# A change to a kernel

A Trainium2 kernel in raw Bass. Each change is traced through the code before it is run; then its result is given, and at the end why.

## The kernel

This version passes the check below. Parts that the changes do not touch are left out, as marked.

~~~python
from contextlib import ExitStack
import numpy as np
import concourse.bass as bass
from concourse import mybir
F32 = mybir.dt.float32
F32R = mybir.dt.float32r
F16 = mybir.dt.float16
I32 = mybir.dt.int32
ALU = mybir.AluOpType
ACT = mybir.ActivationFunctionType
AX = mybir.AxisListType.X
P = 128
B, N, D = 32, 256, 256
T = B * N
TILES = T // P
DH = D // P
# ... lines 17 to 22 left out
TAPS = 7
# ... lines 24 to 26 left out
NH, NKV, HD = 16, 4, 64
GROUPS = TILES // 8
E, TOPK, NG, TG, FF, CAP = 64, 8, 8, 4, 128, 256
# ... lines 30 to 35 left out
CREDIT = 2
# ... lines 37 to 40 left out
class Chain:
    def __init__(self, eng, sem):
        self.eng, self.sem, self.n = eng, sem, 0
    def mark(self, ins):
        ins.then_inc(self.sem, 1)
        self.n += 1
        return self.n
    def reach(self, n):
        self.eng.wait_ge(self.sem, n)
    def link(self, ins):
        self.reach(self.mark(ins))
    def restart(self):
        self.reach(self.n)
        self.eng.sem_clear(self.sem)
# ... lines 55 to 91 left out
    before = (np.arange(NG)[None, :] < np.arange(NG)[:, None]).astype(float)
# ... lines 93 to 102 left out
def build(nc, d, out, sizes):
    ctx = ExitStack()
    with ctx:
        def sb(name, shape, dt=F32):
            return ctx.enter_context(nc.sbuf_tensor(name, shape, dt))
        def sem(name):
            return ctx.enter_context(nc.semaphore(name))
        k = Kept()
        k.dve_chain, k.act_chain, k.pool_chain = sem("dve_chain"), sem("act_chain"), sem("pool_chain")
        k.table = nc.dram_tensor("code_table", [CODES, 2 * D], F32)
        k.token_rows = nc.dram_tensor("token_rows", [T, XW], F32)
        k.z = sb("z", [P, TILES * D])
        k.const = sb("const", [P, sizes["c_f32"]])
        k.idft_high = sb("idft_high", [4 * HIGH, 2, 2, P])
        k.c16 = sb("c16", [P, sizes["c_f16"]], F16)
# ... lines 118 to 129 left out
        k.idx = sb("idx", [P, TILES], I32)
        k.alpha_raw = sb("alpha_raw", [P, 1])
# ... lines 132 to 145 stand in the diff
    def __init__(self, nc, tag):
        self.nc, self.tag, self.ctx = nc, tag, ExitStack()
    def __enter__(self):
        return self
    def __exit__(self, *a):
        return self.ctx.__exit__(*a)
    def sb(self, name, shape, dt=F32):
        return self.ctx.enter_context(self.nc.sbuf_tensor(f"{self.tag}_{name}", shape, dt))
    def bank(self, name, dt=F32):
        return self.ctx.enter_context(self.nc.psum_tensor(f"{self.tag}_ps_{name}", [P, 512], dt))
    def banks(self, name, n):
        return self.ctx.enter_context(self.nc.psum_tensor(f"{self.tag}_ps_{name}", [P, n, 512], F32))
    def sems(self, names):
        return [self.ctx.enter_context(self.nc.semaphore(f"{self.tag}_{n}")) for n in names.split()]
    def block(self):
        return self.ctx.enter_context(self.nc.Block())
def stage_a(nc, d, k):
    with Stage(nc, "a") as st:
        w1_loaded, w2_loaded, c_loaded = st.sems("w1_loaded w2_loaded c_loaded")
        codes_loaded = st.sems("codes0 codes1 codes2 codes3")
        row_stored = st.sems("row_stored0 row_stored1")
        stages = st.sems("up_done gelu_done down_done row_read var_ready rstd_ready row_ready")
        up_done, gelu_done, down_done, row_read, var_ready, rstd_ready, row_ready = stages
        up = [st.bank(f"up{i}") for i in range(2)]
        down = [st.bank(f"down{i}") for i in range(2)]
# ... lines 171 to 184 left out
        def _(sp):
            for s in stages:
                sp.sem_inc(s, CREDIT)
# ... lines 188 to 195 left out
            sp.dma_start(b2, d["tok_b2"].partition_broadcast(P)).then_inc(w2_loaded, 16)
            for g in range(1, 4):
                load_codes(g)
            sp.dma_start(k.const[:, :], d["c_f32"]).then_inc(c_loaded, 16)
            sp.dma_start(k.idft_high[:, :, :, :], d["c_high"].rearrange("p (a b c) -> p a b c", a=2, b=2)
                         ).then_inc(c_loaded, 16)
# ... lines 202 to 207 stand in the diff
                for r in range(4):
                    sp.wait_ge(row_ready, done(g * 4 + r))
                    sp.dma_start(k.table[bass.ds(g * 512 + r * P, P), :], rows[r % 2]).then_inc(row_stored[r % 2], 16)
# ... lines 211 to 213 left out
        def _(pe):
            def body(g):
                for h in range(HC):
                    pe.wait_ge(gelu_done, done(g * HC + (h - 2)))
                    for c in range(DH):
                        mm = nc.tensor.matmul(up[h % 2][:, :], w1[:, c, h * P:(h + 1) * P],
                                              codes_T[:, c, bass.ds(g * 512, 512)], start=c == 0, stop=c == DH - 1)
                    mm.then_inc(up_done, 1)
                for r in range(4):
                    if r == 0:
                        pe.wait_ge(gelu_done, done(g * HC + (HC - 1)))
                        pe.wait_ge(w2_loaded, 16 * 2)
                    pe.wait_ge(row_read, done(g * 4 + (r - 2)))
                    for h in range(HC):
                        mm = nc.tensor.matmul(down[r % 2][:, 0:D], hid[:, h, r * P:(r + 1) * P], w2[:, h, :],
# ... lines 229 to 238 left out
        def _(act):
            act.wait_ge(w1_loaded, 16 * 2)
            with act.Fori(0, 4) as g:
                for h in range(HC):
# ... lines 243 to 245 left out
                    nc.scalar.activation(hid[:, h, :], up[h % 2][:, :], ACT.Gelu_apprx_tanh,
                                         bias=b1[:, h:h + 1]).then_inc(gelu_done, 1)
            act.wait_ge(c_loaded, 16 * 5)
            nc.scalar.activation(k.alpha[:, 0:1], k.alpha_raw[:, :], ACT.Sigmoid)
        @block.gpsimd
        def _(pool):
            pool.wait_ge(c_loaded, 16 * 5)
            with pool.Fori(0, 8) as i:
                for par in range(2):
                    pool.wait_ge(var_ready, done(2 * i + par))
                    pool.sem_inc(k.pool_waited, 1)
                    nc.gpsimd.tensor_tensor(rstd[par], veps[par], k.cols[:, 4:5], ALU.pow).then_inc(rstd_ready, 1)
        @block.vector
        def _(dve):
            ch = Chain(dve, k.dve_chain)
            dve.wait_ge(w2_loaded, 16 * 2)
            with dve.Fori(0, 4) as g:
                for r in range(4):
# ... lines 264 to 266 left out
                    nc.vector.tensor_tensor(row[:, D:2 * D], down[r % 2][:, 0:D], b2, ALU.add).then_inc(row_read, 1)
# ... lines 268 to 273 left out
                                                    ALU.subtract, ALU.mult))
                    nc.vector.tensor_tensor(row[:, D:2 * D], row[:, 0:D], row[:, D:2 * D], ALU.add).then_inc(row_ready, 1)
# ... lines 276 to 291 stand in the diff
        conv = [st.sb(f"conv{i}", [P, DH, 2, 8, HIGH]) for i in range(2)]
        act_in = [st.sb(f"gelu{i}", [P, DH, 2, 2, 4 * HIGH]) for i in range(2)]
# ... lines 294 to 301 left out
        BATCHES, PAIRS = B, B // 2
        @block.sync
# ... lines 304 to 312 stand in the diff
                nc.gpsimd.tensor_copy(tile_idx[slot][:, :], k.idx[:, bass.ds(s * 2, 2)]).then_inc(idx_ready, 1)
                pool.wait_ge(idx_ready, s + 1)
                pool.sem_inc(k.pool_waited, 1)
                for t in range(2):
                    nc.gpsimd.indirect_dma_start(rows[slot][:, t, :], None, k.table[:, :],
                                                 bass.IndirectOffsetOnAxis(ap=tile_idx[slot][:, t:t + 1], axis=0),
                                                 bounds_check=CODES - 1).then_inc(rows_gathered[slot], 16)
            def z_add(s, c):
                pool.wait_ge(summed, done(s))
                pool.sem_inc(k.pool_waited, 1)
                nc.gpsimd.tensor_tensor(k.z[:, bass.ds(s * 2 * D, 2 * D)], k.z[:, bass.ds(s * 2 * D, 2 * D)],
                                        total[c % 4][:, :], ALU.add).then_inc(z_done, 1)
            def free_slot(s):
                pool.wait_ge(dft_done, done(s))
                pool.sem_inc(k.pool_waited, 1)
                pool.wait_ge(kept, done(s))
                pool.sem_inc(k.pool_waited, 1)
            for c in range(4):
                gather(c, c)
            for c in range(4):
                free_slot(c)
                gather(c + 4, c)
# ... lines 335 to 344 left out
        def _(pe):
            def spectrum(i, c):
                s, slot = 4 * i + c, c % 4
                pe.wait_ge(rows_gathered[slot], i * 32 + 32 * (c // 4 + 1))
                pe.wait_ge(high_copied, done(s - 1))
# ... lines 350 to 353 left out
                mm.then_inc(dft_done, 1)
            def gate_up(pair):
                pe.wait_ge(low_copied, done(2 * pair + 1))
                pe.wait_ge(gate_ready, done(pair - 1))
                for o in range(DH):
                    for c in range(DH):
                        mean = k.low_T[:, c, bass.ds(pair * 4 * LOWC, 4 * LOWC)].rearrange("p (q n) -> p q n", n=2 * LOW)[:, :, 0]
                        mm = nc.tensor.matmul(gate_ps[:, o * 8:(o + 1) * 8], gate_w[:, c, o * P:(o + 1) * P], mean,
                                              start=c == 0, stop=c == DH - 1)
                mm.then_inc(gate_mm, 1)
            def gate_turn(s, u, pair):
                pe.wait_ge(gate_ready, done(pair))
                pe.wait_ge(gate_copied, done(s - 1))
# ... lines 367 to 371 left out
                mm.then_inc(gate_turned, 1)
            def mixing(s, u, pair, pair_par):
                if u == 0:
                    pe.wait_ge(gelu_done, done(pair))
                pe.wait_ge(mixed_copied, done(s - 2))
                for r in range(2):
                    for c in range(DH):
                        mm = nc.tensor.matmul(mix_ps[0:4 * HIGH, u, r * D:(r + 1) * D], act_in[pair_par][:, c, r, u, :],
                                              pw[:, r, c, :], start=c == 0, stop=c == DH - 1)
                mm.then_inc(mixed, 1)
            def inverse(s, u):
                pe.wait_ge(mixed_copied, done(s))
                pe.wait_ge(summed, done(s - 2))
# ... lines 385 to 388 left out
                mm.then_inc(back_mm, 1)
            def body(i, j, last=PAIRS):
# ... lines 391 to 401 left out
                inverse(s, 0)
# ... lines 403 to 409 stand in the diff
            for c in range(2):
# ... lines 411 to 418 left out
        def _(act):
            def unpack(s, slot, u, pair, pair_par):
                act.wait_ge(dft_done, done(s))
                spec = spec_ps[:, :, 0:2 * SPEC].rearrange("p c (t n) -> p c t n", t=2)
                nc.scalar.activation(k.low_T[:, :, bass.ds(s * 2 * LOWC, 2 * LOWC)].rearrange("p c (t n) -> p c t n", t=2),
                                     spec[:, :, :, 0:LOWC], ACT.Copy).then_inc(low_copied, 1)
                act.wait_ge(conv_done, done(pair - 2))
# ... lines 426 to 429 left out
                ins.then_inc(high_copied, 1)
                nc.scalar.activation(k.z[:, bass.ds(s * 2 * D, 2 * D)].rearrange("p (t n) -> p t n", t=2),
                                     rows[slot][:, :, D:2 * D], ACT.Copy).then_inc(kept, 1)
            def tap0(s, pair, pair_par):
                act.wait_ge(high_copied, done(s))
                act.wait_ge(gelu_done, done(pair - 2))
# ... lines 436 to 440 left out
                last.then_inc(first_tap, 1)
            def gate_fn(pair):
                act.wait_ge(gate_mm, done(pair))
                act.wait_ge(gate_turned, done(2 * pair - 1))
                nc.scalar.activation(spread[:, :, :], gate_ps[:, 0:DH * 8].unsqueeze(2).to_broadcast([P, DH * 8, CHUNK]),
                                     ACT.Tanh, scale=0.5 / CHUNK).then_inc(gate_ready, 1)
            def gate_copy(s, slot, first=False):
                act.wait_ge(gate_turned, done(s))
                if not first:
                    act.wait_ge(summed, done(s - 4))
                nc.scalar.activation(gate[slot][:, :], turn_ps[:, :], ACT.Copy).then_inc(gate_copied, 1)
            def gelu(pair, pair_par, first=False):
                act.wait_ge(conv_done, done(pair))
                if not first:
                    act.wait_ge(mixed, done(pair * 2 - 3))
                nc.scalar.activation(act_in[pair_par][:, :, :, :, :].rearrange("p c r u n -> p (c r u n)"),
                                     conv[pair_par][:, :, :, :, :].rearrange("p c r q l -> p (c r q l)"), ACT.Gelu
                                     ).then_inc(gelu_done, 1)
            def mix_copy(s, u):
                act.wait_ge(mixed, done(s))
                act.wait_ge(back_mm, done(s - 2))
                nc.scalar.activation(mix[u][:, :, :].rearrange("p r n -> p (r n)"), mix_ps[0:4 * HIGH, u, :],
                                     ACT.Copy).then_inc(mixed_copied, 1)
            def body(i, j, last=PAIRS):
# ... lines 465 to 476 left out
                    tap0(s + 5, pair + 2, j % 2)
# ... lines 478 to 484 stand in the diff
                    unpack(2 * pair + u, 2 * pair + u, u, pair, pair)
# ... lines 486 to 497 left out
        def _(dve):
            ch = Chain(dve, k.dve_chain)
            def convolve(pair, par, marks, taps):
                if taps[0] == 1:
                    dve.wait_ge(first_tap, done(pair))
                for tap in taps:
                    for g in range(4):
# ... lines 505 to 508 left out
                        ins = nc.vector.scalar_tensor_tensor(
                            out=acc, in0=high[par][:, c, r, :, :, tap:tap + HIGH].rearrange("p u q l -> p (u q) l"),
                            scalar=dw[:, r, c, tap:tap + 1], in1=acc, op0=ALU.mult, op1=ALU.add)
                        if tap == TAPS - 1 and g == 3:
                            ins.then_inc(conv_done, 1)
                        else:
                            marks[g] = ch.mark(ins)
            def sum_up(s, slot):
                dve.wait_ge(back_mm, done(s))
                dve.wait_ge(gate_copied, done(s))
                if not (isinstance(s, int) and s < 4):
                    dve.wait_ge(z_done, done(s - 4))
                nc.vector.scalar_tensor_tensor(out=total[slot][:, :], in0=gate[slot][:, :], scalar=1.0,
                                               in1=back_ps[:, slot % 2, :], op0=ALU.add, op1=ALU.mult).then_inc(summed, 1)
# ... lines 523 to 529 left out
                    convolve(pair + 1, (j + 1) % 2, marks, (4, 5, 6))
                sum_up(s, 2 * j % 4)
# ... lines 532 to 538 stand in the diff
            ch.restart()
            rounds = PAIRS // 2 - 1
# ... lines 541 to 545 left out
                body(rounds, j, last=2 - j)
            sum_up(BATCHES - 1, 3)
# ... lines 548 to 562 stand in the diff
        v = [st.sb(f"v{i}", [P, NKV * HD]) for i in range(2)]
        prob = st.sb("prob", [P, 4, 4, P])
# ... lines 565 to 569 left out
        vals = st.sb("vals", [P, NH // 2, P])
# ... lines 571 to 573 left out
        INV = 1.0 / float(np.sqrt(HD))
        @block.sync
# ... lines 576 to 583 stand in the diff
                for par in range(2):
                    g = 2 * i + par
                    pool.wait_ge(kv_mm, done(g - 2))
                    pool.sem_inc(k.pool_waited, 1)
                    nc.gpsimd.tensor_copy(rows[par][:, :, :], k.low_T[:, :, bass.ds(g * P, P)]).then_inc(rows_ready, 1)
        @block.tensor
        def _(pe):
            def q_product(g, par):
# ... lines 592 to 594 left out
                for hp in range(NH // 2):
                    for c in range(DH):
                        mm = nc.tensor.matmul(psA[:, hp // 4, hp % 4 * P:(hp % 4 + 1) * P], q_w[:, c, hp * P:(hp + 1) * P],
                                              rows[par][:, c, :], start=c == 0, stop=c == DH - 1)
                mm.then_inc(q_mm, 1)
            def kv_products(g, par):
                pe.wait_ge(out_copied, done(g - 2))
                pe.wait_ge(low_scaled, done(g - 1))
                for j in range(NKV):
                    for c in range(DH):
                        nc.tensor.matmul(psA[:, 2, j * P:(j + 1) * P], k_w[:, c, j * P:(j + 1) * P], rows[par][:, c, :],
                                         start=c == 0, stop=c == DH - 1)
                for c in range(DH):
                    nc.tensor.matmul(psA[:, 3, 0:NKV * HD], rows[par][:, c, :], v_w[:, c, :], start=c == 0, stop=c == DH - 1)
                for c in range(DH):
                    mm = nc.tensor.transpose(psA[:, 3, NKV * HD + c * P:NKV * HD + (c + 1) * P], rows[par][:, c, :], k.ident)
# ... lines 611 to 630 left out
            def values(g, par, more):
# ... lines 632 to 635 left out
                for jj in range(2):
                    for parity in range(2):
                        for half in range(2):
                            j = 2 * jj + half
                            mm = nc.tensor.matmul(psA[parity * HD:(parity + 1) * HD, jj, half * 2 * P:(half + 1) * 2 * P],
                                                  v[par][:, j * HD:(j + 1) * HD],
# ... lines 642 to 644 left out
            def out_product(g):
                pe.wait_ge(values_act, done(g))
                pe.wait_ge(values_dve, done(g))
                for hp in range(NH // 2):
                    mm = nc.tensor.matmul(psA[:, 2, 0:D], vals[:, hp, :], o_w[:, hp, :], start=hp == 0, stop=hp == NH // 2 - 1)
                mm.then_inc(out_mm, 1)
            def body(g, par, more=True):
# ... lines 652 to 655 left out
                    kv_products(g + 1, 1 - par)
                values(g, par, more)
# ... lines 658 to 664 stand in the diff
                    mm = nc.tensor.matmul(psA[:, hp // 4, hp % 4 * P:(hp % 4 + 1) * P], q_w[:, c, hp * P:(hp + 1) * P],
                                          rows[0][:, c, :], start=c == 0, stop=c == DH - 1)
# ... lines 667 to 675 left out
        def _(act):
# ... lines 677 to 680 left out
            def low_scale(g, par):
                act.wait_ge(kv_copied, done(g))
                act.wait_ge(out_copied, done(g - 2))
                nc.scalar.activation(low_rows[par][:, :], psA[:, 3, NKV * HD:], ACT.Copy, scale=k.alpha[:, 0:1]
                                     ).then_inc(low_scaled, 1)
            def exps(g):
                for n in range(4):
                    act.wait_ge(max_ready, done(g * 4 + n))
                    for i in range(4):
                        ins = nc.scalar.activation(prob[:, n, i, :], prob[:, n, i, :], ACT.Exp, scale=INV,
                                                   bias=shift[:, n, i:i + 1], accum_out=rsum[:, n, i:i + 1])
                    ins.then_inc(exp_done, 1)
            def body(g, par, more=True):
# ... lines 694 to 703 left out
                act.wait_ge(out_mm, done(g - 1))
                nc.scalar.activation(vals[:, 0:4, :].rearrange("p h n -> p (h n)"), psA[:, 0, :], ACT.Copy
                                     ).then_inc(values_act, 1)
                if more:
                    exps(g + 1)
            q_copy(0, 0)
            act.wait_ge(kv_copied, done(0))
            nc.scalar.activation(low_rows[0][:, :], psA[:, 3, NKV * HD:], ACT.Copy, scale=k.alpha[:, 0:1]
                                 ).then_inc(low_scaled, 1)
            exps(0)
# ... lines 714 to 719 left out
        def _(dve):
            ch = Chain(dve, k.dve_chain)
            def kv_copy(g, par):
                dve.wait_ge(kv_mm, done(g))
                nc.vector.tensor_copy(kT[par][:, :, :].rearrange("p j n -> p (j n)"), psA[:, 2, :])
                nc.vector.tensor_copy(v[par][:, :], psA[:, 3, 0:NKV * HD]).then_inc(kv_copied, 1)
# ... lines 726 to 741 left out
            def body(g, par, more=True):
# ... lines 743 to 754 left out
                    row_max(g + 1)
                dve.wait_ge(out_mm, done(g))
                dve.wait_ge(low_scaled, done(g))
                nc.vector.scalar_tensor_tensor(out=k.att[:, bass.ds(g * D, D)], in0=psA[:, 2, 0:D], scalar=k.alpha[:, 0:1],
                                               in1=low_rows[par][:, :], op0=ALU.mult, op1=ALU.subtract).then_inc(out_copied, 1)
            kv_copy(0, 0)
            row_max(0)
            ch.restart()
            with dve.Fori(0, GROUPS // 2 - 1) as i:
                for par in range(2):
# ... lines 765 to 769 left out
def stage_d(nc, d, k, out):
    QT = 4
    STEPS = TILES // QT
    QE = QT * E
# ... lines 774 to 780 stand in the diff
                         "counted total_ready up_mm silu_done hidden_ready down_mm out_ready rows_ready pow_done split_done weights_split weighted")
# ... lines 782 to 791 stand in the diff
        xT_hi = [st.sb(f"xT_hi{i}", [P, DH, QT * P], F32R) for i in range(2)]
# ... lines 793 to 808 left out
        sel = st.sb("sel", [P, QE], F16)
        before = st.sb("before", [P, E], F16)
# ... lines 811 to 815 left out
        route_ps, count_ps = st.bank("route"), st.bank("count")
# ... lines 817 to 819 left out
        def _(sp):
            for s in stages:
# ... lines 822 to 831 stand in the diff
                    sp.wait_ge(rows_ready, done(s))
                    sp.wait_ge(x_ready, done(s))
                    sp.dma_start(k.token_rows[bass.ds(s * QT * P, QT * P), :].rearrange("(t p) n -> p t n", p=P),
                                 x[c][:, :, :]).then_inc(rows_stored[c], 16)
                    sp.wait_ge(out_ready, done(s))
                    sp.dma_start(out[bass.ds(s * QT * P, QT * P), :].rearrange("(t p) n -> p t n", p=P),
                                 res[par][:, :, :]).then_inc(out_stored[par], 16)
            for s in rows_stored:
                sp.wait_ge(s, 16 * (ROUNDS + 1))
            for s in out_stored:
                sp.wait_ge(s, 16 * (STEPS // 2 + 1))
        @block.gpsimd
        def _(pool):
            pool.wait_ge(k.trash_zeroed, 1)
            pool.dma_start(out[T:T + CAP, :].rearrange("(t p) n -> p t n", p=P),
                           k.zeros.rearrange("p (t n) -> p t n", t=HALVES)).then_inc(k.trash_stored, 16)
            def norm_factors(s):
                pool.wait_ge(var_ready, done(s))
                pool.sem_inc(k.pool_waited, 1)
                pool.wait_ge(x_ready, done(s - 1))
                pool.sem_inc(k.pool_waited, 1)
# ... lines 853 to 857 left out
                pool.sem_inc(k.pool_waited, 1)
                nc.gpsimd.tensor_tensor(shift[:, :], neg_mean[:, :], rstd[:, :], ALU.mult).then_inc(rstd_ready, 1)
            def split_x(s, par):
                pool.wait_ge(xT_ready, done(s))
                pool.sem_inc(k.pool_waited, 1)
                pool.wait_ge(up_mm, done(2 * s - 3))
                pool.sem_inc(k.pool_waited, 1)
# ... lines 865 to 868 left out
            def weights(s, slot):
                w = x[slot][:, :, D:XW]
                pool.wait_ge(weighted, done(s))
                pool.sem_inc(k.pool_waited, 1)
# ... lines 873 to 875 left out
                nc.gpsimd.tensor_tensor(w, w, winv[:, :].unsqueeze(2).to_broadcast([P, QT, E]), ALU.mult).then_inc(rows_ready, 1)
            def totals(s):
                pool.wait_ge(chosen, done(s))
                pool.sem_inc(k.pool_waited, 1)
                pool.wait_ge(counts_mm, done(s))
                pool.sem_inc(k.pool_waited, 1)
                for t in range(QT - 1):
                    ch.link(nc.gpsimd.tensor_tensor(before[:, :], before[:, :], sel[:, t * E:(t + 1) * E], ALU.add))
                nc.gpsimd.tensor_tensor(before[:, :], before[:, :], sel[:, (QT - 1) * E:QT * E], ALU.add).then_inc(total_ready, 1)
# ... lines 885 to 888 left out
            pool.wait_ge(counts_zeroed, 2)
# ... lines 890 to 909 left out
        def _(pe):
# ... lines 911 to 943 left out
            def down_product(s, par, tiles):
                if tiles[0] == 0:
                    pe.wait_ge(hidden_ready, done(s * 2 + 1))
                for t in tiles:
                    for f in range(2):
                        mm = nc.tensor.matmul(x_ps[:, t // 2, t % 2 * D:(t % 2 + 1) * D], hidden[par][:, f, t * P:(t + 1) * P],
                                              down[:, f, :], start=f == 0, stop=f == 1)
                if tiles[-1] == QT - 1:
                    mm.then_inc(down_mm, 1)
            def count(s):
# ... lines 954 to 956 left out
                for t in range(QT):
                    to = count_ps[:, t * E:(t + 1) * E]
                    nc.tensor.matmul(to, k.ones, before[:, :], start=True, stop=False)
                    for u in range(t):
                        nc.tensor.matmul(to, k.ones, sel[:, u * E:(u + 1) * E], start=False, stop=False)
                    mm = nc.tensor.matmul(to, k.tri, sel[:, t * E:(t + 1) * E], start=False, stop=True)
                mm.then_inc(counts_mm, 1)
            def body(i, c, left=STEPS):
# ... lines 965 to 973 left out
                if left > 1:
# ... lines 975 to 988 stand in the diff
                    body(i, c)
# ... lines 990 to 992 left out
        def _(act):
            def normalise(i, c):
# ... lines 995 to 997 left out
                for t in range(QT):
                    ins = nc.scalar.activation(x[slot][:, t, 0:D], h[slot][:, t, :], ACT.Identity, scale=rstd[:, t:t + 1],
                                               bias=shift[:, t:t + 1])
                ins.then_inc(x_ready, 1)
            def turn_copy(s, par):
                act.wait_ge(turned, done(s))
                act.wait_ge(up_mm, done(2 * s - 3))
                for to in (xT[par], xT_hi[par]):
                    ins = nc.scalar.activation(to[:, :, :].rearrange("p c n -> p (c n)"),
# ... lines 1007 to 1016 left out
            def body(i, c, left=STEPS):
# ... lines 1018 to 1022 left out
                    normalise(i, c + 2)
                if left > 1:
                    score(s + 1, nxt)
                    silu_fn(s + 1, 0)
            normalise(0, 0)
            normalise(0, 1)
            act.wait_ge(turned, done(0))
            for to in (xT[0], xT_hi[0]):
                ins = nc.scalar.activation(to[:, :, :].rearrange("p c n -> p (c n)"),
# ... lines 1032 to 1041 left out
        def _(dve):
# ... lines 1043 to 1045 left out
            def token_norm(s, slot):
                dve.wait_ge(low_mm, done(s))
                dve.wait_ge(rstd_ready, done(s - 1))
                for b in range(2):
                    ch.mark(tt(h[slot][:, 2 * b:2 * b + 2, :].rearrange("p t n -> p (t n)"), low_ps[:, b, :],
                               k.z[:, bass.ds(s * QT * D + b * 2 * D, 2 * D)], ALU.add))
                ch.reach(ch.n)
                for t in range(QT):
                    ins = nc.vector.bn_stats(stats[:, t, :], h[slot][:, t, :])
                    if t == 0:
                        ins.then_inc(h_ready, 1)
                    else:
                        ch.mark(ins)
                ch.reach(ch.n)
                for t in range(QT):
                    ins = nc.vector.bn_aggr(mv[:, t, :], stats[:, t, :])
                ins.then_inc(var_ready, 1)
# ... lines 1063 to 1088 left out
            def choose(s):
                ch.reach(ch.n)
                ch.link(nc.vector.scalar_tensor_tensor(
                    out=biased[:, :].rearrange("p (g e) -> p g e", e=E // NG),
                    in0=l3[:, :].unsqueeze(2).to_broadcast([P, QT * NG, E // NG]), scalar=float(TG),
                    in1=biased[:, :].rearrange("p (g e) -> p g e", e=E // NG), op0=ALU.is_lt, op1=ALU.mult))
                for t in range(QT):
                    ch.mark(nc.vector.max(best[:, t, :], biased[:, t * E:(t + 1) * E]))
                ch.reach(ch.n)
                for t in range(QT):
                    ch.mark(nc.vector.match_replace(taken[:, t * E:(t + 1) * E], best[:, t, :],
                                                    biased[:, t * E:(t + 1) * E], NEG))
# ... lines 1101 to 1115 left out
            def result(i, c):
# ... lines 1117 to 1120 left out
                    ins = tt(res[par][:, 2 * b:2 * b + 2, :].rearrange("p t n -> p (t n)"), x_ps[:, b, :],
                             h[c][:, 2 * b:2 * b + 2, :].rearrange("p t n -> p (t n)"), ALU.add)
# ... lines 1123 to 1129 stand in the diff
            nc.vector.memset(before[:, :], 0.0).then_inc(counts_zeroed, 1)
# ... lines 1131 to 1137 stand in the diff
                    token_norm(s + 2, (c + 2) % ROUND)
                act_mul(s, par, 1)
                rank_groups(s, par)
                choose(s)
                weigh(s, c, par)
                if left > 1:
# ... lines 1144 to 1156 stand in the diff
                for c in range(ROUND):
                    body(i, c)
# ... lines 1159 to 1162 left out
def stage_e(nc, d, k, out):
    PAIRS, LEAD, AHEAD, ROUND = E // 2, 4, 3, 4
    LOOPS = (PAIRS - LEAD) // 2
    with Stage(nc, "e") as st:
        w_loaded = st.sems("w_loaded0 w_loaded1 w_loaded2 w_loaded3")
        gathered = st.sems("gathered0 gathered1 gathered2 gathered3")
        added = st.sems("added0 added1")
        stages = st.sems("indices_ready gi_ready counts_mm counts_copied bounds_ready tile_found picked compared turned xT_ready "
                         "gate_mm up_mm gate_ready hidden_ready down_mm weights_ready scaled")
        (indices_ready, gi_ready, counts_mm, counts_copied, bounds_ready, tile_found, picked, compared, turned, xT_ready,
         gate_mm, up_mm, gate_ready, hidden_ready, down_mm, weights_ready, scaled) = stages
        cts = st.sb("cts", [P, P], F16)
        bounds = st.sb("bounds", [P, 2])
        hot = st.sb("hot", [P, CAP], F16)
# ... lines 1177 to 1196 left out
        def _(sp):
            for s in stages:
                sp.sem_inc(s, CREDIT)
            def load(i, c):
                sp.dma_start(w[c][:, :], d["experts"][bass.ds(ROUND * i + c, 1), :, :].rearrange("a p n -> p (a n)")
                             ).then_inc(w_loaded[c], 16)
# ... lines 1203 to 1209 left out
        def _(pool):
            def gather(i, c):
                s, slot = ROUND * i + c, c % ROUND
                pool.wait_ge(gi_ready, done(s))
                pool.sem_inc(k.pool_waited, 1)
                if not (isinstance(s, int) and s < ROUND):
                    pool.wait_ge(turned, done(s - ROUND))
                    pool.sem_inc(k.pool_waited, 1)
# ... lines 1218 to 1221 left out
            def add(i, c):
                s, par = ROUND * i + c, c % 2
                pool.wait_ge(scaled, done(s))
                pool.sem_inc(k.pool_waited, 1)
                if not (isinstance(s, int) and s == 0):
                    pool.wait_ge(added[1 - par], 64 * i + 32 * ((c + 1) // 2))
                    pool.sem_inc(k.pool_waited, 1)
# ... lines 1229 to 1245 left out
            for s in added:
                pool.wait_ge(s, 32 * (E // 2))
        @block.tensor
        def _(pe):
# ... lines 1250 to 1277 left out
            def expand(i, c):
# ... lines 1279 to 1281 left out
                pe.wait_ge(w_loaded[slot], 16 * i + 16 * (c // ROUND + 1))
# ... lines 1283 to 1314 left out
        def _(act):
# ... lines 1316 to 1328 left out
            def gate_fn(s, par):
                act.wait_ge(gate_mm, done(s))
                act.wait_ge(hidden_ready, done(s - 2))
                nc.scalar.activation(gate[par][:, :], gate_ps[:, 0:CAP], ACT.Silu).then_inc(gate_ready, 1)
# ... lines 1333 to 1363 left out
        def _(dve):
# ... lines 1365 to 1404 left out
            def act_mul(i, c):
                s, par = ROUND * i + c, c % 2
                dve.wait_ge(gate_ready, done(s))
# ... lines 1408 to 1442 left out
def kernel(x, L0_tok_codebook, L0_tok_W1, L0_tok_b1, L0_tok_W2, L0_tok_b2, L0_attn_q_w, L0_attn_k_w, L0_attn_v_w,
# ... lines 1444 to 1454 left out
    dw = _np.stack([a_(L0_attn_dw_r)[:, 0], a_(L0_attn_dw_i)[:, 0]]).reshape(2, DH, P, TAPS).transpose(2, 0, 1, 3)
    k_T = a_(L0_attn_k_w).reshape(NKV, 1, HD, D).repeat(2, 1).reshape(NKV * 2 * HD, D).T
# ... lines 1457 to 1482 left out
~~~

## The check

Each version is built for the chip and then run in the instruction-level simulator with its race detector on. The run must end, and the outputs must be finite and agree with the reference within bounds. A version can fail by a data race, a semaphore race, a deadlock, NaN or inf, wrong values, a read of memory that it has not written, or a refusal by the build. The simulator fills memory that was never written with NaN and refuses most reads of bytes that still belong to an earlier tile.

## Change 1, to the kernel above

~~~diff
--- before.py
+++ after.py
@@ -132,14 +132,28 @@
         k.alpha = sb("alpha", [P, 1])
         k.low_T = sb("low_T", [P, DH, TILES * LOWC])
         k.att = sb("att", [P, GROUPS * D])
-        k.counts = sb("counts", [P, 1 + E * TILES], F16)
+        k.counts = sb("counts", [P, 2 + E * TILES], F16)
         k.gather_idx = sb("gather_idx", [P, E, HALVES], I32)
         k.scatter_idx = sb("scatter_idx", [P, E, HALVES], I32)
         k.zeros = sb("zeros", [P, HALVES * D])[:, :]
         k.trash_zeroed, k.trash_stored, k.pool_waited = sem("trash_zeroed"), sem("trash_stored"), sem("pool_waited")
-        stage_a(nc, d, k)
-        stage_b(nc, d, k)
-        stage_c(nc, d, k)
+        k.b_loaded, k.c_loaded, k.d_loaded = sem("b_loaded"), sem("c_loaded"), sem("d_loaded")
+        k.route = sb("route", [P, DH, E])
+        k.shared = sb("shared", [P, DH, 2 * D])
+        k.down = sb("down", [P, DH, D])
+        k.bias = sb("bias", [P, E])
+        k.o_w = k.counts[:, 0:NH * D].bitcast(F32).rearrange("p (c n) -> p c n", c=NH // 2)
+        with Stage(nc, "cw") as cw:
+            k.q_w = cw.sb("q_w", [P, DH, NH * HD])
+            k.k_w = cw.sb("k_w", [P, DH, NKV * 2 * HD])
+            k.v_w = cw.sb("v_w", [P, DH, NKV * HD])
+            with Stage(nc, "bw") as bw:
+                k.pw = bw.sb("pw", [P, 2, DH, D])
+                k.gate_w = bw.sb("gate_w", [P, DH, D])
+                k.dw = bw.sb("dw", [P, 2, DH, TAPS])
+                stage_a(nc, d, k)
+                stage_b(nc, d, k)
+            stage_c(nc, d, k)
         stage_d(nc, d, k, out)
         stage_e(nc, d, k, out)
 class Stage:
@@ -202,6 +216,9 @@
             sp.dma_start(k.c16[:, :], d["c_f16"]).then_inc(c_loaded, 16)
             sp.dma_start(k.idx[:, :], d["x"]).then_inc(c_loaded, 16)
             sp.dma_start(k.alpha_raw[:, :], d["alpha_raw"].partition_broadcast(P)).then_inc(c_loaded, 16)
+            sp.dma_start(k.pw[:, :, :, :], d["pw_T"].rearrange("r (c p) n -> p r c n", p=P)).then_inc(k.b_loaded, 16)
+            sp.dma_start(k.gate_w[:, :, :], d["gate_wT"].rearrange("(c p) n -> p c n", p=P)).then_inc(k.b_loaded, 16)
+            sp.dma_start(k.dw[:, :, :, :], d["dw"].rearrange("p (r c t) -> p r c t", r=2, c=DH)).then_inc(k.b_loaded, 16)
             for s in row_stored:
                 sp.sem_inc(s, 16)
             with sp.Fori(0, 4) as g:
@@ -276,16 +293,14 @@
                 ch.restart()
 def stage_b(nc, d, k):
     with Stage(nc, "b") as st:
-        w_loaded, pads_zeroed = st.sems("w_loaded pads_zeroed")
+        pads_zeroed = st.sems("pads_zeroed")[0]
         rows_gathered = st.sems("rows_gathered0 rows_gathered1 rows_gathered2 rows_gathered3")
         idx_ready = st.sems("idx_ready")[0]
         stages = st.sems("dft_done gate_mm gate_turned mixed back_mm low_copied high_copied first_tap gate_ready gate_copied "
                          "gelu_done mixed_copied conv_done summed z_done kept")
         (dft_done, gate_mm, gate_turned, mixed, back_mm, low_copied, high_copied, first_tap, gate_ready, gate_copied,
          gelu_done, mixed_copied, conv_done, summed, z_done, kept) = stages
-        pw = st.sb("pw", [P, 2, DH, D])
-        gate_w = st.sb("gate_w", [P, DH, D])
-        dw = st.sb("dw", [P, 2, DH, TAPS])
+        pw, gate_w, dw = k.pw, k.gate_w, k.dw
         rows = [st.sb(f"rows{i}", [P, 2, 2 * D]) for i in range(4)]
         tile_idx = [st.sb(f"tile_idx{i}", [P, 2], I32) for i in range(4)]
         high = [st.sb(f"high{i}", [P, DH, 2, 2, 4, PAD + HIGH]) for i in range(2)]
@@ -304,9 +319,8 @@
         def _(sp):
             for s in stages:
                 sp.sem_inc(s, CREDIT)
-            sp.dma_start(pw[:, :, :, :], d["pw_T"].rearrange("r (c p) n -> p r c n", p=P)).then_inc(w_loaded, 16)
-            sp.dma_start(gate_w[:, :, :], d["gate_wT"].rearrange("(c p) n -> p c n", p=P)).then_inc(w_loaded, 16)
-            sp.dma_start(dw[:, :, :, :], d["dw"].rearrange("p (r c t) -> p r c t", r=2, c=DH)).then_inc(w_loaded, 16)
+            for w, name in ((k.q_w, "q_T"), (k.k_w, "k_T"), (k.v_w, "v_T"), (k.o_w, "o_T")):
+                sp.dma_start(w[:, :, :], d[name].rearrange("(c p) n -> p c n", p=P)).then_inc(k.c_loaded, 16)
         @block.gpsimd
         def _(pool):
             def gather(s, slot):
@@ -403,7 +417,7 @@
                 if last > 1:
                     gate_turn(s + 3, 1, pair + 1)
                 inverse(s + 1, 1)
-            pe.wait_ge(w_loaded, 16 * 3)
+            pe.wait_ge(k.b_loaded, 16 * 3)
             for c in range(4):
                 spectrum(0, c)
             gate_up(0)
@@ -478,7 +492,7 @@
                 if last > 1:
                     gate_copy(s + 3, nxt + 1)
                     gelu(pair + 1, (j + 1) % 2)
-            act.wait_ge(w_loaded, 16 * 3)
+            act.wait_ge(k.b_loaded, 16 * 3)
             act.wait_ge(pads_zeroed, 2)
             for pair in range(2):
                 for u in range(2):
@@ -532,7 +546,7 @@
             for t in range(2):
                 nc.vector.memset(high[t][:, :, :, :, :, 0:PAD].rearrange("p c r u q l -> p (c r u q) l"), 0.0
                                  ).then_inc(pads_zeroed, 1)
-            dve.wait_ge(w_loaded, 16 * 3)
+            dve.wait_ge(k.b_loaded, 16 * 3)
             convolve(0, 0, [0] * 4, range(1, TAPS))
             for j in range(2):
                 body(0, j)
@@ -548,15 +562,11 @@
             ch.restart()
 def stage_c(nc, d, k):
     with Stage(nc, "c") as st:
-        w_loaded = st.sems("w_loaded")[0]
         stages = st.sems("rows_ready q_mm kv_mm q_copied kv_copied scores_mm biased max_ready exp_done normed turned "
                          "turned_act turned_dve values_mm values_act values_dve out_mm out_copied low_scaled")
         (rows_ready, q_mm, kv_mm, q_copied, kv_copied, scores_mm, biased, max_ready, exp_done, normed, turned,
          turned_act, turned_dve, values_mm, values_act, values_dve, out_mm, out_copied, low_scaled) = stages
-        q_w = st.sb("q_w", [P, DH, NH * HD])
-        k_w = st.sb("k_w", [P, DH, NKV * 2 * HD])
-        v_w = st.sb("v_w", [P, DH, NKV * HD])
-        o_w = st.sb("o_w", [P, NH // 2, D])
+        q_w, k_w, v_w, o_w = k.q_w, k.k_w, k.v_w, k.o_w
         rows = [st.sb(f"rows{i}", [P, DH, P]) for i in range(2)]
         qT = [st.sb(f"qT{i}", [P, NH // 2, P]) for i in range(2)]
         kT = [st.sb(f"kT{i}", [P, NKV, P]) for i in range(2)]
@@ -576,8 +586,9 @@
         def _(sp):
             for s in stages:
                 sp.sem_inc(s, CREDIT)
-            for w, name in ((q_w, "q_T"), (k_w, "k_T"), (v_w, "v_T"), (o_w, "o_T")):
-                sp.dma_start(w[:, :, :], d[name].rearrange("(c p) n -> p c n", p=P)).then_inc(w_loaded, 16)
+            for w, name in ((k.route, "route_T"), (k.shared, "shared_T"), (k.down, "down_T")):
+                sp.dma_start(w[:, :, :], d[name].rearrange("(c p) n -> p c n", p=P)).then_inc(k.d_loaded, 16)
+            sp.dma_start(k.bias[:, :], d["e_bias"].partition_broadcast(P)).then_inc(k.d_loaded, 16)
         @block.gpsimd
         def _(pool):
             with pool.Fori(0, GROUPS // 2) as i:
@@ -658,7 +669,7 @@
                 if more:
                     scores(g + 1, 1 - par)
                 out_product(g)
-            pe.wait_ge(w_loaded, 16 * 4)
+            pe.wait_ge(k.c_loaded, 16 * 4)
             pe.wait_ge(rows_ready, done(0))
             for hp in range(NH // 2):
                 for c in range(DH):
@@ -774,7 +785,7 @@
     ROUND = 4
     ROUNDS = STEPS // ROUND
     with Stage(nc, "d") as st:
-        w_loaded, counts_zeroed = st.sems("w_loaded counts_zeroed")
+        counts_zeroed = st.sems("counts_zeroed")[0]
         rows_stored = st.sems("rows_stored0 rows_stored1 rows_stored2 rows_stored3")
         out_stored = st.sems("out_stored0 out_stored1")
         stages = st.sems("low_mm h_ready var_ready rstd_ready x_ready turned xT_ready route_mm scores_ready chosen counts_mm "
@@ -782,10 +793,7 @@
         (low_mm, h_ready, var_ready, rstd_ready, x_ready, turned, xT_ready, route_mm, scores_ready, chosen, counts_mm,
          counted, total_ready, up_mm, silu_done, hidden_ready, down_mm, out_ready, rows_ready, pow_done,
          split_done, weights_split, weighted) = stages
-        route = st.sb("route", [P, DH, E])
-        shared = st.sb("shared", [P, DH, 2 * D])
-        down = st.sb("down", [P, DH, D])
-        bias = st.sb("bias", [P, E])
+        route, shared, down, bias = k.route, k.shared, k.down, k.bias
         h = [st.sb(f"h{i}", [P, QT, D]) for i in range(ROUND)]
         x = [st.sb(f"x{i}", [P, QT, XW]) for i in range(ROUND)]
         xT = [st.sb(f"xT{i}", [P, DH, QT * P]) for i in range(2)]
@@ -822,10 +830,6 @@
                 sp.sem_inc(s, CREDIT)
             for s in rows_stored + out_stored:
                 sp.sem_inc(s, 16)
-            sp.dma_start(route[:, :, :], d["route_T"].rearrange("(c p) n -> p c n", p=P)).then_inc(w_loaded, 16)
-            sp.dma_start(shared[:, :, :], d["shared_T"].rearrange("(c p) n -> p c n", p=P)).then_inc(w_loaded, 16)
-            sp.dma_start(down[:, :, :], d["down_T"].rearrange("(c p) n -> p c n", p=P)).then_inc(w_loaded, 16)
-            sp.dma_start(bias[:, :], d["e_bias"].partition_broadcast(P)).then_inc(w_loaded, 16)
             with sp.Fori(0, ROUNDS) as i:
                 for c in range(ROUND):
                     s, par = ROUND * i + c, c % 2
@@ -975,14 +979,14 @@
                     up(s + 1, nxt, 0)
                 down_product(s, par, (2, 3))
                 count(s)
-            pe.wait_ge(w_loaded, 16 * 4)
-            pe.wait_ge(counts_zeroed, 2)
-            pe.wait_ge(weights_split, 2 + CREDIT)
+            pe.wait_ge(k.d_loaded, 16 * 4)
             low_bins(0, 0)
             low_bins(0, 1)
             turn(0, 0)
             routing(0, 0)
+            pe.wait_ge(weights_split, 2 + CREDIT)
             up(0, 0, 0)
+            pe.wait_ge(counts_zeroed, 2)
             low_bins(0, 2)
             with pe.Fori(0, ROUNDS - 1) as i:
                 for c in range(ROUND):
@@ -1123,7 +1127,7 @@
                 ins.then_inc(out_ready, 1)
             def count(s):
                 dve.wait_ge(counts_mm, done(s))
-                to = k.counts[:, 1:].rearrange("p (e t) -> p t e", e=E)[:, bass.ds(s * QT, QT), :]
+                to = k.counts[:, 1:1 + E * TILES].rearrange("p (e t) -> p t e", e=E)[:, bass.ds(s * QT, QT), :]
                 nc.vector.tensor_scalar(to, count_ps[:, 0:QE].rearrange("p (t e) -> p t e", t=QT), COUNT_MAX, None, ALU.min
                                         ).then_inc(counted, 1)
             ch.link(nc.vector.memset(k.zeros, 0.0))
@@ -1131,7 +1135,7 @@
             nc.vector.memset(k.counts[:, 0:1], 0.0).then_inc(counts_zeroed, 1)
             nc.vector.memset(l3[:, :], 0.0).then_inc(k.trash_zeroed, 1)
             ch.restart()
-            dve.wait_ge(w_loaded, 16 * 4)
+            dve.wait_ge(k.d_loaded, 16 * 4)
             def body(i, c, left=STEPS):
                 s, par = ROUND * i + c, c % 2
                 if left > 2:
@@ -1144,13 +1148,13 @@
                     act_mul(s + 1, 1 - par, 0)
                 result(i, c)
                 count(s)
+            token_norm(0, 0)
+            token_norm(1, 1)
             flat = [q[:, :, :].rearrange("p c n -> p (c n)") for q in (shared, shared_hi, shared_lo)]
             nc.vector.tensor_copy(flat[1], flat[0]).then_inc(weights_split, 1)
             dve.wait_ge(weights_split, 1 + CREDIT)
             tt(flat[2], flat[0], shared_hi[:, :, :].bitcast(F32).rearrange("p c n -> p (c n)"), ALU.subtract
                ).then_inc(weights_split, 1)
-            token_norm(0, 0)
-            token_norm(1, 1)
             act_mul(0, 0, 0)
             ch.restart()
             with dve.Fori(0, ROUNDS - 1) as i:
~~~

### Trace

1. Hunks in order.
 - build: `k.counts` grows from 4097 to 4098 F16 columns. It adds semaphores `b_loaded`, `c_loaded`, `d_loaded` and persistent `route`, `shared`, `down`, `bias`. `k.o_w` becomes an F32 view of counts columns 0..4095. Scope `cw` (q_w, k_w, v_w) spans stages a to c, and scope `bw` (pw, gate_w, dw) spans a and b.
 - stage_a sync: three DMAs into pw, gate_w, dw on `b_loaded`.
 - stage_b: local weights and `w_loaded` go; sync now loads q_w, k_w, v_w, o_w on `c_loaded`; PE, ACT and DVE waits are renamed to `b_loaded`.
 - stage_c: local weights go; sync loads route, shared, down, bias on `d_loaded`; the PE wait becomes `c_loaded`.
 - stage_d: local weights, their loads and `w_loaded` go; PE waits are reordered; the count view gets an explicit end; two `token_norm` calls move before the weight split.

2. Is the `o_w` view legal? NH*D = 16*256 = 4096 F16 = 8192 bytes, so F32 gives 2048 = 8 chunks of 256, matching the old `[P, NH // 2, D]`. A row is now 4098*2 = 8196 bytes, which is 2049 whole F32 words; 4097 columns would have been 8194 bytes. The slice starts at column 0, so alignment follows the tensor's base. Dim 0 still steps one row, as the Trainium skill's SBUF page requires. Uses `w[:, :, :]` and `o_w[:, hp, :]` index a 3-D view of the old shape. The numbers agree.

3. Does anything else touch counts while it holds weights? The o_w DMA is issued in stage b. The last read is in stage c's `out_product`. The printed writers are stage d's `nc.vector.memset(k.counts[:, 0:1], 0.0)` and `count`. Stage c's block ends before stage d's starts, and the kernel already reuses stage memory across those block boundaries (stage c's tiles over stage b's). No printed line in a, b or c writes counts.

4. Column 4097 is never written by anything printed. `count` now takes `1:1 + E * TILES`, 4096 columns = 64*64, so `rearrange("p (e t) -> p t e", e=E)` still gives t = 64. With `1:` it would have had 4097 columns, which 64 does not divide. Stage e reads counts in lines left out; whether any spans to the end cannot be seen, and the verdict does not rest on it.

5. Stage b weights: three increments of 16 on `b_loaded`, and each of PE, ACT and DVE waits for 48. No partial value is waited for, so the skill's warning about intermediate DMA counts does not bite. The semaphore is outside stage a, so DMAs still running when stage a's block ends hit live memory and a live semaphore. `bw` was entered before stage a and leaves after stage b, last in first out. Every load lands before a stage b reader passes its wait.

6. Stage c weights: four DMAs give 64, and PE waits `k.c_loaded, 16 * 4` before its first q_w matmul. The printed readers of q_w, k_w, v_w and o_w are all on PE. `cw` outlives stage c. Could a DMA write over stage b tiles? q_w, k_w and v_w are their own allocations, disjoint from bw and b. Closed by the scope order.

7. Stage d weights: route, shared, down, bias give 64; PE waits 64 and DVE waits 64 ahead of any read. These are the two engines that waited on the old `w_loaded` in printed lines. The destinations are persistent and not otherwise used in stages a to c.

8. Space. Persistent growth is 512 + 4096 + 2048 + 256 + 2 = 6914 bytes. Stage a gains 14336 (cw) and 6256 (bw) more, about 27.5 KB; stage b gains about 21.2 KB; stage c loses its own 8192-byte o_w; stage d is about level; stage e gains 6.9 KB. Known persistent pieces are z 65536, low_T 2*1024*4 = 8192, att 8192, counts 8196. Stage b's printed rows are 16384, and its conv and act_in tiles are of order 4 KB each. The exact totals cannot be formed, since several shapes are left out, but nothing printed points near 208 KiB.

9. Stage d PE order. Is `weights_split` needed earlier? It guards shared_hi and shared_lo, whose writers are the DVE copy and subtract; the wait at 2 + CREDIT = 4 now stands directly before `up(0, 0, 0)`. The bodies of `low_bins`, `turn`, `routing` and `up` are left out; by name and by the printed allocations the split pair serves the `shared` product. `counts_zeroed` guards `before` and counts column 0. PE's printed read of `before` is in `count`, first called in the loop body, after the moved wait.

10. Can the new order deadlock? DVE now runs: memsets, d_loaded wait, token_norm(0), token_norm(1), split, act_mul. token_norm(0) waits `low_mm`, which PE's `low_bins(0, 0)` supplies without needing the split. token_norm(1) waits for `low_mm` of step 1 and `rstd_ready` done(0); Pool's norm_factors(0) needs var_ready(0) and x_ready(-1), the latter being credit. Pool's `counts_zeroed, 2` is met by memsets ahead of token_norm. PE's turn and routing need x and xT from ACT, which need rstd, not the split. Then DVE splits, weights_split goes 2 to 3 to 4, and PE goes on to `up`. act_mul(0, 0, 0) needs that product, and it comes after the split. No cycle. With the old PE order, PE would have waited for the split while DVE waited for low_mm; moving the PE wait removes exactly that.

11. DVE hazards after the move. The subtract reads shared_hi, and `dve.wait_ge(weights_split, 1 + CREDIT)` needs credit 2 plus the copy's own increment, so it orders the read after the write. `token_norm` marks and reaches `ch` internally as before, starting after `ch.restart()`; the split adds no marks. stats reuse between token_norm 0 and 1 is covered by the rstd_ready wait, which follows var_ready(0). act_mul shares no printed buffer with the split except through PE.

12. Weighing. No fault is met on the printed lines. The riskiest new access is the o_w load into counts: 2049-word rows and the stage order close it, with `k.c_loaded` at 64 guarding the reads. What remains is the unseen stage e counts indexing and the exact space totals. The forecast is that the version passes.

Verdict before the run: it passes the check (chance of passing: 85 in 100).

### Result

The version failed with a semaphore race.

~~~text
SemaphoreRace: Activation (I-1110) increments semaphore 146:b_kept from 4 to 5 and is not ordered after Pool (I-541)'s wait for it >= 3, which can be met by SP (I-495) (incremented it to 2) and also by this update: on hardware the wait may pass after either.
~~~

## Trying a fix

Stage b's SP credits every semaphore in `stages` with CREDIT = 2; `kept` is last. Pool's wait for `kept` >= 3, `done(0)` in `free_slot(0)`, counts those 2 and ACT's first increment. ACT's increment from 4 to 5 is its third. Formerly SP credited before issuing the `w_loaded` DMAs, so the 48 waited for on PE, ACT and DVE also ordered those engines after all credits. `b_loaded` is filled by DMAs issued in stage a, so it carries no such order. `dft_done`, credited first, supplies none for `kept`: ACT alone could reach 3. The step 5 reading covered data only. Each stage needs an SP increment issued after its credits and counted by those waits. Stages c and d have the same slip with `c_loaded` and `d_loaded`; one increment beside each credit loop restores every old edge.

~~~diff
--- before.py
+++ after.py
@@ -320,4 +320,5 @@
             for s in stages:
                 sp.sem_inc(s, CREDIT)
+            sp.sem_inc(k.b_loaded, 16)
             for w, name in ((k.q_w, "q_T"), (k.k_w, "k_T"), (k.v_w, "v_T"), (k.o_w, "o_T")):
                 sp.dma_start(w[:, :, :], d[name].rearrange("(c p) n -> p c n", p=P)).then_inc(k.c_loaded, 16)
@@ -418,5 +419,5 @@
                     gate_turn(s + 3, 1, pair + 1)
                 inverse(s + 1, 1)
-            pe.wait_ge(k.b_loaded, 16 * 3)
+            pe.wait_ge(k.b_loaded, 16 * 4)
             for c in range(4):
                 spectrum(0, c)
@@ -493,5 +494,5 @@
                     gate_copy(s + 3, nxt + 1)
                     gelu(pair + 1, (j + 1) % 2)
-            act.wait_ge(k.b_loaded, 16 * 3)
+            act.wait_ge(k.b_loaded, 16 * 4)
             act.wait_ge(pads_zeroed, 2)
             for pair in range(2):
@@ -547,5 +548,5 @@
                 nc.vector.memset(high[t][:, :, :, :, :, 0:PAD].rearrange("p c r u q l -> p (c r u q) l"), 0.0
                                  ).then_inc(pads_zeroed, 1)
-            dve.wait_ge(k.b_loaded, 16 * 3)
+            dve.wait_ge(k.b_loaded, 16 * 4)
             convolve(0, 0, [0] * 4, range(1, TAPS))
             for j in range(2):
@@ -587,4 +588,5 @@
             for s in stages:
                 sp.sem_inc(s, CREDIT)
+            sp.sem_inc(k.c_loaded, 16)
             for w, name in ((k.route, "route_T"), (k.shared, "shared_T"), (k.down, "down_T")):
                 sp.dma_start(w[:, :, :], d[name].rearrange("(c p) n -> p c n", p=P)).then_inc(k.d_loaded, 16)
@@ -670,5 +672,5 @@
                     scores(g + 1, 1 - par)
                 out_product(g)
-            pe.wait_ge(k.c_loaded, 16 * 4)
+            pe.wait_ge(k.c_loaded, 16 * 5)
             pe.wait_ge(rows_ready, done(0))
             for hp in range(NH // 2):
@@ -831,4 +833,5 @@
             for s in rows_stored + out_stored:
                 sp.sem_inc(s, 16)
+            sp.sem_inc(k.d_loaded, 16)
             with sp.Fori(0, ROUNDS) as i:
                 for c in range(ROUND):
@@ -980,5 +983,5 @@
                 down_product(s, par, (2, 3))
                 count(s)
-            pe.wait_ge(k.d_loaded, 16 * 4)
+            pe.wait_ge(k.d_loaded, 16 * 5)
             low_bins(0, 0)
             low_bins(0, 1)
@@ -1136,5 +1139,5 @@
             nc.vector.memset(l3[:, :], 0.0).then_inc(k.trash_zeroed, 1)
             ch.restart()
-            dve.wait_ge(k.d_loaded, 16 * 4)
+            dve.wait_ge(k.d_loaded, 16 * 5)
             def body(i, c, left=STEPS):
                 s, par = ROUND * i + c, c % 2
~~~

The waits become 64 for `b_loaded` and 80 for `c_loaded` and `d_loaded`: all DMA increments plus SP's 16. None can pass before both the weights and the credits are in, and no wait uses a partial count. SP waits for nothing before these increments, so no cycle arises, and no space is added. The remaining risk is a second fault in stage d's reordered waits or in unseen accesses to `k.counts`; both look sound on the printed lines. Chance of passing: 86 in 100.

The patched version passed the check.

The run confirms that the reported race is gone and that no other fault shows; the patched version was not run on a chip. The patch cures the fault for the check and keeps every load in its earlier stage. It gives up only that the waits on the load semaphores in stages b, c and d could pass before SP's credits there. The hunks for stages c and d were not run alone, so the need for them is not proven.

## Why change 1 failed

The message applies this rule. An increment that a wait for at least a count does not count is safe when it is ordered after the wait, or after the increments that the wait counted; it races only when it is ordered after neither. ACT's increment from 4 to 5 was ordered neither after Pool's wait nor after SP's credit, which that wait counted.

By the code a chip is not harmed: a late credit only lowers the count and delays Pool, and SP gives it unconditionally.

On a chip. Only the checker objects to this; by the code and the pages no harm to the result on a chip follows (not run).

The trace in hindsight. Step 5 stopped short, though what it says of the data holds. It says "three increments of 16 on `b_loaded`, and each of PE, ACT and DVE waits for 48" and closes on data arrival. It assumed that a load wait protects only the loaded bytes. The diff shows the removed DMAs directly below `sp.sem_inc(s, CREDIT)`.

Following `kept` from SP's credit through `unpack` to `free_slot` would have shown the failure: no printed wait that remains on ACT's side rests on anything that SP does after that credit.

Steps 6 and 7 make the same omission: they count to 64 and check readers, not whether the new waits still follow the credits of stages c and d. No run shows whether those two stages would have failed. Step 10 uses credit ("the latter being credit") without asking what orders it. Step 12 is false where it finds no fault on the printed lines and calls the `o_w` load the riskiest access: the credit loop, the removed loads and the waits on `kept` are all printed, and the forecast of a pass was wrong. The space sums 6914, 14336 and 6256 recount correctly.

To carry over. When a load moves to an earlier block, list what its issuing engine did just before it: the old completion wait may also have ordered other engines after semaphore credits. For each wait that counts a credit, check that every increment that it does not count, and by which it can also be met, still follows either that wait or the increments it counts, the credit included.
